# A change to a kernel

A Trainium2 kernel in raw Bass. Each change is traced through the code before it is run; then its result is given, and at the end why.

## The inputs

From the reference program:

~~~python
kernel_name = 'mk_seq_postln_d4_jaxref_r8_66d21c'
~~~

The reference program's inputs, by name, type and shape:

~~~text
L0_attn_tokens: float32 [8, 256, 128]
L0_attn_norm_w: float32 [128]
L0_attn_a: float32 [16, 64, 64]
L0_attn_b: float32 [16, 8, 64]
L0_attn_c: float32 [16, 64, 8]
L0_attn_skip: float32 [16, 8]
L0_attn_w_out: float32 [128, 128]
L0_attn_b_out: float32 [128]
L0_ffn_router_w: float32 [8, 128]
L0_ffn_w1: float32 [8, 128, 256]
L0_ffn_w2: float32 [8, 256, 128]
L1_attn_latent_queries: float32 [1, 64, 16, 8]
L1_attn_W_k: float32 [128, 128]
L1_attn_W_v: float32 [128, 128]
L1_attn_W_g: float32 [1024, 128]
L1_attn_W_p: float32 [128, 128]
L1_ffn_gate_w: float32 [64, 128]
L1_ffn_gate_bias: float32 [64]
L1_ffn_eg_w: float32 [64, 64, 128]
L1_ffn_eu_w: float32 [64, 64, 128]
L1_ffn_ed_w: float32 [64, 128, 64]
L1_ffn_sg_w: float32 [128, 128]
L1_ffn_su_w: float32 [128, 128]
L1_ffn_sd_w: float32 [128, 128]
L2_attn_Wq: float32 [128, 128]
L2_attn_Wk: float32 [128, 128]
L2_attn_Wv: float32 [128, 256]
L2_attn_Wg: float32 [128, 256]
L2_attn_Wgk: float32 [128, 4]
L2_attn_bgk: float32 [4]
L2_attn_Wo: float32 [256, 128]
L2_attn_gnorm_w: float32 [64]
L2_ffn_router_w: float32 [160, 128]
L2_ffn_expert_bias: float32 [160]
L2_ffn_w_gate: float32 [160, 64, 128]
L2_ffn_w_down: float32 [160, 128, 64]
L2_ffn_w_gate_shared: float32 [64, 128]
L2_ffn_w_down_shared: float32 [128, 64]
L3_attn_ln1_w: float32 [6, 128]
L3_attn_ln1_b: float32 [6, 128]
L3_attn_wq: float32 [6, 128, 128]
L3_attn_wk: float32 [6, 128, 128]
L3_attn_wv: float32 [6, 128, 128]
L3_attn_wo: float32 [6, 128, 128]
L3_attn_bo: float32 [6, 128]
L3_attn_ln2_w: float32 [6, 128]
L3_attn_ln2_b: float32 [6, 128]
L3_attn_w1: float32 [6, 128, 512]
L3_attn_w2: float32 [6, 512, 128]
L3_ffn_router_prob: float32 [4, 256, 4]
L3_ffn_norm_w: float32 [128]
L3_ffn_norm_b: float32 [128]
L3_ffn_q_w: float32 [128, 128]
L3_ffn_q_b: float32 [128]
L3_ffn_k_w: float32 [128, 128]
L3_ffn_k_b: float32 [128]
L3_ffn_v_w: float32 [128, 128]
L3_ffn_v_b: float32 [128]
L3_ffn_o_w: float32 [128, 128]
L3_ffn_o_b: float32 [128]
~~~

## The kernel

This version passes the check below. Parts that the changes do not touch are left out, as marked.

~~~python
from contextlib import ExitStack
import numpy as np
import concourse.bass as bass
from concourse import mybir
STAGES = '01234567'
F32 = mybir.dt.float32
BF16 = mybir.dt.bfloat16
F16 = mybir.dt.float16
ALU = mybir.AluOpType
ACT = mybir.ActivationFunctionType
AX = mybir.AxisListType
B, T, C = 8, 256, 128
N = B * T
P = 128
NT = N // P
NQ = 4
QW = N // NQ
LN_EPS = 1e-5
LN2 = 0.6931471805599453
QUARTER = T // 4
class Sems:
    def __init__(self, nc):
        self.nc, self.n, self.held = nc, 0, []
    def new(self, *names):
        out = []
        for name in names:
            guard = self.nc.semaphore(f"{name}_{self.n}")
            out.append(guard.__enter__())
            self.held.append((guard, out[-1]))
            self.n += 1
        return out if len(out) > 1 else out[0]
# ... lines 32 to 41 left out
        for guard, _ in self.held:
# ... lines 43 to 46 left out
class Norm:
    def __init__(self, nc, S, ctx):
        def sb(name, shape):
            return ctx.enter_context(nc.sbuf_tensor(f"nm_{name}{S.sems.n}", shape, F32))
        self.nc, self.S = nc, S
        self.stats, self.mv = sb("stat", [P, NT, 6]), sb("mv", [P, NT, 2])
        self.logv, self.rstd, self.shifts = sb("lg", [P, NT]), sb("rs", [P, NT]), sb("sh", [P, NT])
        self.rows = sb("x", [P, NT, C])
        self.rows_in, self.stats_s, self.aggr_s, self.log_s, self.rstd_s, self.shift_s, self.normed_act, self.normed_dve, \
            self.back, self.copied, self.high_s, self.whole = S.sems.new(
                *(f"nm_{n}" for n in ("rows_in", "stats", "aggr", "log", "rstd", "shift", "normed_act", "normed_dve", "back",
                                      "copied", "high", "whole")))
    SEQ = (0, 2, 1, 3)
    def cut(self, g):
        return slice(g * QW, (g + 1) * QW)
    def tiles(self, g):
        return slice(4 * g, 4 * g + 4)
    def full(self, engine, g):
        engine.wait_ge(self.copied, g + 1)
    def ready(self, engine, g):
        engine.wait_ge(self.whole, g + 1)
    def tensor(self, pe):
        nc, S, ps = self.nc, self.S, self.S.psum
        for g in self.SEQ:
            for j in range(4):
                i = 4 * g + j
                last = nc.tensor.transpose(ps[:, g, j * C:(j + 1) * C], S.rT[:, i * P:(i + 1) * P], S.ident[:])
            last.then_inc(self.rows_in, 1)
        for g in range(NQ):
            if g % 2 == 0:
# ... lines 77 to 82 left out
    def vector(self, dve):
        nc, S, ps, mv = self.nc, self.S, self.S.psum, self.mv
# ... lines 85 to 94 left out
        def shift(n):
            tiles = self.tiles(self.SEQ[n])
            dve.wait_ge(self.rstd_s, n + 1)
            nc.vector.scalar_tensor_tensor(out=self.shifts[:, tiles], in0=mv[:, tiles, 0], scalar=-1.0,
                                           in1=self.rstd[:, tiles], op0=ALU.mult, op1=ALU.mult).then_inc(self.shift_s, 1)
        def normalise(n):
            g = self.SEQ[n]
            dve.wait_ge(self.rstd_s, n + 1)
            for i in range(4 * g, 4 * g + 4):
                last = nc.vector.tensor_scalar(self.rows[:, i, :], ps[:, g, i % 4 * C:(i % 4 + 1) * C], mv[:, i, 0:1],
                                               self.rstd[:, i:i + 1], ALU.subtract, ALU.mult)
            last.then_inc(self.normed_dve, 1)
        statistics(0)
        statistics(1)
        shift(0)
        statistics(2)
        shift(1)
        statistics(3)
        normalise(2)
# ... lines 114 to 124 stand in the diff
        def scale(n):
            tiles = self.tiles(self.SEQ[n])
            act.wait_ge(self.aggr_s, n + 1)
            nc.scalar.activation(self.logv[:, tiles], self.mv[:, tiles, 1], ACT.Ln, bias=S.eps_ap(LN_EPS))\
                .then_inc(self.log_s, 1)
            act.wait_ge(self.log_s, n + 1)
            nc.scalar.activation(self.rstd[:, tiles], self.logv[:, tiles], ACT.Exp, scale=-0.5).then_inc(self.rstd_s, 1)
        def normalise(n):
            g = self.SEQ[n]
            act.wait_ge(self.shift_s, n + 1)
            for i in range(4 * g, 4 * g + 4):
                last = nc.scalar.activation(self.rows[:, i, :], ps[:, g, i % 4 * C:(i % 4 + 1) * C], ACT.Identity,
                                            bias=self.shifts[:, i:i + 1], scale=self.rstd[:, i:i + 1])
            last.then_inc(self.normed_act, 1)
        scale(0)
        scale(1)
        normalise(0)
# ... lines 142 to 153 stand in the diff
    W = GP * B
    HALF = N // 2
    ps = S.psum
    with ExitStack() as ctx:
        def sb(name, shape, dt=F32):
            return ctx.enter_context(nc.sbuf_tensor(name, shape, dt))
        rows = sb("rn_rows", [P, NT, C])
# ... lines 161 to 169 left out
        s_hi = sb("rn_s_hi", [P, 2 * K, NP * B], F16)
        s_lo = sb("rn_s_lo", [P, 2 * K, NP * B], F16)
        xn_hi = sb("rn_xn_hi", [P, N], F16)
        xn_lo = sb("rn_xn_lo", [P, N], F16)
        xs = sb("rn_xs", [96, 4, N], F16)
        b_s = sb("rn_bs", [96, NP, P], F16)
        w_parts = sb("rn_weights", [P, 4, NP, P], F16)
# ... lines 177 to 184 left out
        id_got, idb_got, a_got, b_got, c_got, o_got = S.sems.new(
            "load_ident", "load_identb", "rnn_a_got", "rnn_b_got", "rnn_c_got", "rnn_o_got")
        kept_got, cols_got = S.sems.new("kept_got", "load_cols")
        later_full, later_hi, later_lo = S.sems.new("rnn_later_full", "rnn_later_hi", "rnn_later_lo")
        kept = [name for name in S.kept if not name.endswith(("_hi", "_lo"))]
        rows_got = [S.sems.new(f"load_rows{g}") for g in range(4)]
        xs_got = [S.sems.new(f"rnn_xs_got{g}") for g in range(4)]
        raw_up, base_s, sq_s, std_s, rstd_s, xr_s, rows_s = S.sems.new(
            "rms_raw_up", "rms_base", "rms_sq", "rms_std", "rms_rstd", "rms_scaled", "rms_rows_up")
        xhi_s, xn_s, xlo_s, at_s, athi_s, atlo_s, bhi_s, b_s_done, chi_s, c_done = S.sems.new(
            "rnn_xn_hi", "rnn_xn", "rnn_xn_lo", "rnn_at", "rnn_at_hi", "rnn_at_lo", "rnn_b_hi", "rnn_b_split",
            "rnn_c_hi", "rnn_c_split")
        mm_done = S.sems.new("rnn_mm_first", "rnn_mm_second")
        hi_done = S.sems.new("rnn_hi_first", "rnn_hi_second")
        full_done = S.sems.new("rnn_full_first", "rnn_full_second")
        lo_done = S.sems.new("rnn_lo_first", "rnn_lo_second")
        outs_ready, outs_used, y_ready, eps_s = S.sems.new("rnn_outs_ready", "rnn_outs_used", "l0_y_ready", "eps_set")
# ... lines 202 to 360 left out
        def _(act):
# ... lines 362 to 369 left out
            nc.scalar.activation(sd[:], ms[:], ACT.Sqrt, bias=S.eps_ap(1e-4), scale=1.0 / C).then_inc(std_s, 1)
# ... lines 371 to 373 left out
            nc.scalar.activation(by_parity(xn_hi, 0), turned_rows(4), ACT.Identity, scale=norm_w).then_inc(xhi_s, 1)
            nc.scalar.activation(by_time(xnT, 0), turned_rows(4), ACT.Identity, scale=norm_w).then_inc(xn_s, 1)
# ... lines 376 to 389 left out
        def _(dve):
# ... lines 391 to 399 left out
            nc.vector.reciprocal(rs[:], sd[:]).then_inc(rstd_s, 1)
# ... lines 401 to 410 left out
            def outs(w):
                dve.wait_ge(outs_ready, w + 1)
                cut = slice(w * K * B, (w + 1) * K * B)
                nc.vector.scalar_tensor_tensor(out=outsT[:, cut], in0=xnT[:, cut], scalar=skip, in1=out_bank(w),
                                               op0=ALU.mult, op1=ALU.add).then_inc(outs_used, 1)
            for t in range(T):
                for g in range(2):
                    dve.wait_ge(full_done[g], t + 1)
                    cut = slice(g * W, (g + 1) * W)
# ... lines 420 to 425 left out
            for g in range(NQ):
                dve.wait_ge(y_ready, g + 1)
                cut = slice(g * QW, (g + 1) * QW)
                nc.vector.tensor_tensor(rT_v[:, g * 64:(g + 1) * 64], base[:, cut].rearrange("p (t b) -> p t b", b=B),
                                        ps[:, g, :].rearrange("p (t b) -> p t b", b=B), ALU.add)
SENTINEL, TAKEN = -1e30, -2e30
class Router:
    def __init__(self, nc, S, ctx, norm, tag, E, EX, rows, w_router, top_k, score, weigh, bias=None, groups=None):
        def sb(name, shape, dt=F32):
            return ctx.enter_context(nc.sbuf_tensor(f"{tag}_{name}", shape, dt))
        self.norm = norm
# ... lines 437 to 453 stand in the diff
        h, c, q = self.turns[n]
# ... lines 455 to 493 stand in the diff
                act.wait_ge(self.biased, h + 1)
                nc.scalar.activation(self.sc[:, halves[h], 0:E], self.raw[:, halves[h], :], ACT.Sigmoid)\
                    .then_inc(self.exp_s, 1)
        if self.weigh == "softmax":
# ... lines 498 to 532 stand in the diff
                step(nc.vector.tensor_copy(want[:, self.halves[h], 0:k], self.top[:, self.halves[h], 0:k]))
            for i in tiles:
                last = nc.vector.match_replace(into[:, i, :], want[:, i, :], values[:, i, :], taken)
            step(last)
# ... lines 537 to 585 stand in the diff
        scores(0)
# ... lines 587 to 601 stand in the diff
    HB = 2 * UB
    NB = 3 if gated else 4
    ON_POOL = () if gated else ()
    ON_DVE = tuple(n for n in range(NQ) if n not in ON_POOL)
    ps = S.psum
    acc = [ps[:, n, :] for n in range(NQ)]
    gate_done, up_done, act_done, hu_done, hw_done, hi_done, lo_dve, lo_pool, down_done, split_hi, split_done, \
        split_start = S.sems.new(*(f"{tag}_{n}" for n in ("gate", "up", "act", "hu", "hw", "hi", "lo_dve", "lo_pool", "down",
                                                          "split_hi", "split", "split_start")))
    slot_got = [S.sems.new(f"{tag}_slot{s}") for s in range(UB)]
    comb_got = [S.sems.new(f"{tag}_comb_got{s}") for s in range(UB)]
    loaded = S.sems.new(f"{tag}_loaded")
    x_hi, x_lo = S.x_hi, S.x_lo
    def sb(name, shape, dt):
        return ctx.enter_context(nc.sbuf_tensor(f"{tag}_{name}", shape, dt))
    comb = sb("comb", [P, UB, N], F32)
    stage = sb("stage", [P, UB, COLS], F32)
    w_hi, w_lo = sb("whi", [P, UB, COLS], F16), sb("wlo", [P, UB, COLS], F16)
    h = sb("h", [P, 2, QW], F32) if gated else None
    hw_pool = sb("hwp", [P, NQ, QW], F32)
    hw_hi, hw_lo = sb("hwhi", [P, HB, QW], F16), sb("hwlo", [P, HB, QW], F16)
    warm = sb("warm", [P, 1], F32)
    def open_sums():
        for n in range(NQ):
            nc.tensor.matmul(acc[n], S.ident[:], S.xT[:, n * QW:(n + 1) * QW], start=True, stop=False,
# ... lines 627 to 635 left out
    def each_body(engine, body):
        body(fixed, lambda each: each, True)
        with engine.Fori(0, U // UB - 1) as j:
            body(lambda unit, per, more: j * (UB * per) + ((UB + unit) * per + more),
                 lambda each: j * each + 2 * each, False)
    def wait_low(engine, at, k):
        s, n = k // NQ, k % NQ
        lo, own = (lo_pool, ON_POOL) if n in ON_POOL else (lo_dve, ON_DVE)
        engine.wait_ge(lo, at(s, len(own), own.index(n) + 1))
    with nc.Block(no_gpsimd_drain=True) as block:
        @block.sync
        def _(sp):
            def spread(row, s):
                many = 2 if halves else 1
                sp.dma_start(comb[:, s, :], route.rows[bass.ds(row, many)].unsqueeze(0)
                             .broadcast_to([P // many, many, N])).then_inc(comb_got[s], 16)
            for s in range(UB):
                sp.dma_start(stage[:, s, :], weights[s]).then_inc(slot_got[s], 16)
            for dst, src in loads:
                sp.dma_start(dst, src).then_inc(loaded, 16)
            route.sync(sp)
            sp.wait_ge(route.stored, 16 * len(route.turns))
            for s in range(1 if halves else 0, UB):
                spread(2 * (s - 1) if halves else s // 2, s)
            with sp.Fori(0, U // UB - 1) as j:
                for s in range(UB):
                    sp.wait_ge(split_done, j * UB + (s + 1))
                    sp.dma_start(stage[:, s, :], weights[bass.ds(j * UB + (UB + s), 1)]
                                 .rearrange("u p c -> p (u c)")).then_inc(slot_got[s], 16)
                    sp.wait_ge(hw_done, j * (NQ * UB) + (NQ * s + NQ))
# ... lines 666 to 671 stand in the diff
            def low(at, k):
                pool.wait_ge(hi_done, at(k // NQ, NQ, k % NQ + 1))
                nc.gpsimd.tensor_tensor(hw_lo[:, k % HB, :], weighted(k), hw_hi[:, k % HB, :], ALU.subtract)\
                    .then_inc(lo_pool, 1)
            def body(at, turn, first):
                for s in range(UB):
# ... lines 678 to 693 left out
            for n, (full, hi, lo) in enumerate(later):
                nc.gpsimd.tensor_copy(hi, full).then_inc(split_hi, 1)
                pool.wait_ge(split_hi, U + n + 1)
                nc.gpsimd.tensor_tensor(lo, full, hi, ALU.subtract).then_inc(split_done, 1)
# ... lines 698 to 700 left out
        def _(pe):
# ... lines 702 to 715 left out
            def body(at, turn, first):
                for k in range(NQ * UB):
# ... lines 718 to 720 left out
                    if gated:
                        if not first or k > 0:
                            pe.wait_ge(act_done, at(s, NQ, n))
                        product(ps[:, 4, :], slice(0, P), s, n).then_inc(gate_done, 1)
# ... lines 725 to 730 left out
                    if gated:
                        product(bank(k), slice(P, 2 * P), s, n).then_inc(up_done, 1)
                    else:
                        product(bank(k), slice(0, P), s, n).then_inc(gate_done, 1)
# ... lines 735 to 742 left out
        def _(act):
# ... lines 744 to 746 left out
            def high(k):
                nc.scalar.activation(hw_hi[:, k % HB, :], weighted(k), ACT.Copy).then_inc(hi_done, 1)
# ... lines 749 to 789 left out
def moe(nc, S, tag, E, weights, rows, halves, func, gated, UB, later=(), loads=(), **routing):
    with ExitStack() as ctx:
        norm = Norm(nc, S, ctx)
        route = Router(nc, S, ctx, norm, f"{tag}r", E, rows.shape[0], rows, **routing)
# ... lines 794 to 807 left out
def pipeline(eng, n, lag, step, unroll=2, head=None):
# ... lines 809 to 818 left out
def wait(eng, sem, j, k, unroll=2):
# ... lines 820 to 828 left out
def products(nc, out, lhs, rhs, first=True, last=True, skip=False):
    (a_hi, a_lo), (b_hi, b_lo) = lhs, rhs
    nc.tensor.matmul(out, a_hi, b_hi, start=first, stop=False, skip_group_check=skip)
    nc.tensor.matmul(out, a_hi, b_lo, start=False, stop=False, skip_group_check=skip)
    return nc.tensor.matmul(out, a_lo, b_hi, start=False, stop=last, skip_group_check=skip)
def l1_attn(nc, S, A):
    H, L, D, CH = 16, 64, 8, 128
    NCH = T // CH
    NP = H // 2
    VW = 2 * D + 2
    SC = D ** -0.5
    PARTS = 2 * H
    ps = S.psum
    w_hi, w_lo, rope, mask, own, at_hi, at_lo, rows, neg_k, neg_g = (
        S.kept["la_" + n] for n in ("hi", "lo", "rope", "mask", "own", "ath", "atl", "rows", "negk", "negg"))
    with ExitStack() as ctx:
        def sb(name, shape, dt=F32):
            return ctx.enter_context(nc.sbuf_tensor(name, shape, dt))
# ... lines 847 to 851 left out
        norm = Norm(nc, S, ctx)
        G_AT, Q_AT = 4 * P, 4 * P + H * L
        k_up, v_up, v_clear, v_high, v_on, rope_s = S.sems.new("la_kup", "la_vup", "la_vclear", "la_vhigh", "la_von", "la_rope")
        with (nc.sbuf_tensor("la_kc", [P, 2, 512], F32) as kc,
              nc.sbuf_tensor("la_kr", [P, 2, 512], F32) as kr,
# ... lines 857 to 929 left out
        rec, rec_own = sb("lb_rec", [P, H]), sb("lb_recown", [P, H, 2])
# ... lines 931 to 933 left out
        s_up, max_s, neg_hi_s, neg_s, neg_up, neg_on, t_up, exp_s, high_s, low_s, o_up, rec_s, own_s = S.sems.new(
# ... lines 935 to 956 left out
        def _(pe):
# ... lines 958 to 971 left out
            def turned(u):
                pe.wait_ge(neg_on, u + 1)
                for m in range(2):
                    wait(pe, high_s, 2 * (u - 1) + m + 1)
                    out = ps[:, 4 + m, :]
                    if u < B:
                        products(nc, out, (key(k_hi, u), key(k_lo, u)), cols(Q_AT + m * 512, 512), last=False, skip=True)
                    for c in range(4):
                        part = out[:, c * P:(c + 1) * P]
                        if u < B:
                            last = nc.tensor.matmul(part, neg_k[:, 4 * m + c, :], rows[:, u % 2, :], start=False,
                                                    stop=(c == 3), skip_group_check=True)
                        else:
                            products(nc, part, cols(G_AT + (4 * m + c) * P), (S.x_hi[:, token(u - B)], S.x_lo[:, token(u - B)]),
                                     last=False)
                            last = nc.tensor.matmul(part, neg_g[:, 4 * m + c, :], rows[:, u % 2, :], start=False, stop=True)
                    last.then_inc(t_up, 1)
            def values(u):
# ... lines 990 to 995 left out
                for c in range(NP):
# ... lines 997 to 999 left out
                    if u < B:
                        right, width = [t[:, u, c].rearrange("p n d -> p (n d)") for t in (v_hi, v_lo)], NCH * VW
                    else:
                        right, width = [t[:, (u - B) // 2, c, :] for t in (at_hi, at_lo)], VW
# ... lines 1004 to 1027 left out
        def _(act):
            for s in range(STEPS):
# ... lines 1030 to 1037 left out
                if (u := unit(s, 1)) is not None:
                    wait(act, o_up, u - 1)
                    for m in range(2):
                        half = slice(m * 512, (m + 1) * 512)
# ... lines 1042 to 1046 left out
        def _(pool):
            for s in range(STEPS):
                if (u := unit(s, 1)) is not None:
                    for m in range(2):
                        half = slice(m * 512, (m + 1) * 512)
# ... lines 1052 to 1067 left out
        def _(dve):
            for s in range(STEPS):
# ... lines 1070 to 1088 left out
                if (u := unit(s, 3)) is not None:
                    dve.wait_ge(o_up, u + 1)
                    if u < B:
                        sums = ps[:, VALUES, 0:NP * NCH * VW].rearrange("p (c n d) -> p c n d", c=NP, n=NCH)
                        scale = rec[:].rearrange("p (c n) -> p c n", n=NCH)
# ... lines 1094 to 1103 left out
                    else:
                        i = u - B
                        sums = ps[:, VALUES, 0:NP * VW].rearrange("p (c d) -> p c d", c=NP)
                        scale = rec[:].rearrange("p (c h) -> p c h", h=2)
# ... lines 1108 to 1113 left out
def l2_attn(nc, S, A):
# ... lines 1115 to 1118 left out
    ps = S.psum
    WN = 2 * P + 2 * HV + H
    with ExitStack() as ctx:
        def sb(name, shape, dt):
            return ctx.enter_context(nc.sbuf_tensor(name, shape, dt))
# ... lines 1124 to 1142 left out
        norm = Norm(nc, S, ctx)
# ... lines 1144 to 1146 left out
        with (nc.sbuf_tensor("lg_z", [P, NT, H], F32) as z,
              nc.sbuf_tensor("lg_abs", [P, NT, H], F32) as za,
              nc.sbuf_tensor("lg_e", [P, NT, H], F32) as e,
              nc.sbuf_tensor("lg_l", [P, NT, H], F32) as lg,
# ... lines 1151 to 1205 left out
            def _(act):
                def parts(n):
                    cut = slice(n * QW, (n + 1) * QW)
                    act.wait_ge(qk_up, n + 1)
                    for h in range(H):
                        r = slice(h * DK, (h + 1) * DK)
                        nc.scalar.activation(q_hi[r, h, cut], ps[r, n, :], ACT.Copy)
                    nc.scalar.activation(k_hi[:, cut], ps[:, 4 + n, :], ACT.Copy).then_inc(qk_hi, 1)
# ... lines 1214 to 1232 left out
            def _(dve):
                def parts(n):
                    cut = slice(n * QW, (n + 1) * QW)
                    dve.wait_ge(qk_hi, n + 1)
                    for h in range(H):
                        r = slice(h * DK, (h + 1) * DK)
                        nc.vector.tensor_tensor(q_lo[r, h, cut], ps[r, n, :], q_hi[r, h, cut], ALU.subtract)
                    nc.vector.tensor_tensor(k_lo[:, cut], ps[:, 4 + n, :], k_hi[:, cut], ALU.subtract).then_inc(qk_lo, 1)
# ... lines 1241 to 1274 left out
        with (nc.sbuf_tensor("lh_d", [P, 2, PAIRS], F32) as d,
              nc.sbuf_tensor("lh_at", [P, 2, PAIRS], F32) as at,
              nc.sbuf_tensor("lh_athi", [P, 4, PAIRS], F16) as at_hi,
              nc.sbuf_tensor("lh_logs", [P, NT, H], F32) as logs,
              nc.sbuf_tensor("lh_rs", [P, NT, H], F32) as rs,
              nc.sbuf_tensor("lh_onhi", [P, NQ, 2, QW], F16) as on_hi,
              nc.sbuf_tensor("lh_onlo", [P, NQ, 2, QW], F16) as on_lo,
              nc.sbuf_tensor("lh_atlo", [P, 4, PAIRS], F16) as at_lo,
              nc.Block(no_gpsimd_drain=True) as block):
            STEPS = B * H + 13
            def quarter(k, lag):
# ... lines 1286 to 1348 left out
                def step(k):
                    if live(0, k, B * H):
                        wait(act, gs_up, k + 1)
                        wait(act, at_s, k - 1)
                        seq, h = k // H, k % H
                        for a, (lo, hi) in enumerate(((0, T), (T, PAIRS))):
                            mine = neg_G[:, a, bass.ds(seq, 1), h:h + 1].rearrange("p b h -> p (b h)")
                            last = nc.scalar.activation(d[:, k % 2, lo:hi], ps[:, k % 2, lo:hi], ACT.Exp, bias=mine)
                        last.then_inc(exp_s, 1)
                    if live(0, k - 1, B * H):
                        wait(act, at_s, k)
                        wait(act, o_up, k - 4)
                        nc.scalar.activation(at_hi[:, (k - 1) % 4, :], at[:, (k - 1) % 2, :], ACT.Copy).then_inc(hi_s, 1)
                    if k % H == 3 and live(0, k - 4, B * H):
                        b = (k - 4) // H
                        wait(act, o_up, H * (b + 1))
                        wait(act, og_s, b - 1)
                        nc.scalar.activation(sq[:, b % 2, :], ps[:, 4 + b % 2, :], ACT.Square).then_inc(sq_s, 1)
                    if (n := quarter(k, 12)) is not None:
                        four = slice(4 * n, 4 * n + 4)
                        act.wait_ge(og_s, 2 * n + 2)
                        nc.scalar.activation(logs[:, four, :], ms[:, four, :], ACT.Ln, bias=S.eps_ap(1e-5), scale=1.0 / DV).then_inc(ln_s, 1)
                        act.wait_ge(ln_s, n + 1)
                        nc.scalar.activation(rs[:, four, :], logs[:, four, :], ACT.Exp, scale=-0.5).then_inc(rs_s, 1)
                    if (n := quarter(k, 16)) is not None:
                        act.wait_ge(t_up, n + 1)
                        nc.scalar.activation(on_hi[:, n], ps[:, 6:8, :], ACT.Copy).then_inc(t_hi, 1)
# ... lines 1376 to 1379 left out
                def step(k):
                    if live(0, k - 1, B * H):
                        c = (k - 1) % 2
                        wait(dve, exp_s, k)
                        wait(dve, sc_up, k)
                        wait(dve, lo_s, k - 2)
                        nc.vector.scalar_tensor_tensor(out=at[:, c, :], in0=ps[:, 2 + c, 0:PAIRS], scalar=DK ** -0.5,
                                                       in1=d[:, c, :], op0=ALU.mult, op1=ALU.mult).then_inc(at_s, 1)
                    if live(0, k - 2, B * H):
                        wait(dve, hi_s, k - 1)
                        nc.vector.tensor_tensor(at_lo[:, (k - 2) % 4, :], at[:, k % 2, :], at_hi[:, (k - 2) % 4, :],
                                                ALU.subtract).then_inc(lo_s, 1)
                    if k % H == 3 and live(0, k - 4, B * H):
                        b = (k - 4) // H
                        wait(dve, sq_s, b + 1)
                        two = slice(b * TB, (b + 1) * TB)
                        nc.vector.tensor_reduce(ms[:, two, :].rearrange("p i h -> p (i h)"),
                                                sq[:, b % 2, :].rearrange("p (i v) -> p i v", v=DV), AX.X, ALU.add)
                        nc.vector.tensor_tensor(og[:, two, :].rearrange("p i v -> p (i v)"), ps[:, 4 + b % 2, :],
                                                gate[:, two, :].rearrange("p i v -> p (i v)"), ALU.mult).then_inc(og_s, 1)
                    if (n := quarter(k, 17)) is not None:
                        dve.wait_ge(t_hi, n + 1)
                        nc.vector.tensor_tensor(on_lo[:, n], ps[:, 6:8, :], on_hi[:, n], ALU.subtract).then_inc(t_lo, 1)
                    if (n := quarter(k, 20)) is not None:
                        cut = slice(n * QW, (n + 1) * QW)
                        dve.wait_ge(y_up, n + 1)
                        nc.vector.tensor_tensor(S.rT[:, cut], S.xT[:, cut], ps[:, 6, :], ALU.add).then_inc(r_s, 1)
# ... lines 1407 to 1409 left out
def l3(nc, S, A, out):
    DEPTH = A["lj_w"].shape[0]
    H, DH, FF = 8, 16, 4
    HG = 4 * H
# ... lines 1414 to 1416 left out
    ps = S.psum
    with ExitStack() as ctx:
        def sb(name, shape, dt=F32):
            return ctx.enter_context(nc.sbuf_tensor(name, shape, dt))
# ... lines 1421 to 1426 left out
        rows, rows2 = sb("lj_rows", [P, N]), x0
# ... lines 1428 to 1435 left out
        y, x_hi, x_lo, xT = S.rT, S.x_hi, S.x_lo, S.xT
        in_rows, in_stats, in_aggr, in_log, in_rstd, in_normed, in_back, in_y, in_hi, in_lo = [
            S.sems.new(f"la_{n}", f"lb_{n}") for n in ("rows", "stats", "aggr", "log", "rstd", "normed", "back", "y", "hi", "lo")]
# ... lines 1439 to 1452 left out
        def turns():
# ... lines 1454 to 1458 left out
        def cut(g, width=QW):
# ... lines 1460 to 1464 left out
        def whole(layer, n):
# ... lines 1466 to 1662 left out
        def _(act):
            fill, step_on = ffn.scalar(act)
            nc.scalar.preload_act_table_set("natural_log_exp_and_others")
            def turn(g, layer, step):
                top, low = home(g)
                tiles = cut(g, 4)
                at = norm_at(layer, step, "rs")
                if at:
                    s, m = at
                    act.wait_ge(in_aggr[s], nth(m, g))
                    if layer == DEPTH:
                        nc.scalar.activation(logv[:, tiles], mv[:, tiles, 1], ACT.Ln, bias=S.eps_ap(LN_EPS ** 2),
                                             scale=1.0 + LN_EPS).then_inc(in_log[s], 1)
# ... lines 1676 to 1744 left out
        def _(dve):
            fill, step_on = ffn.vector(dve)
            def turn(g, layer, step):
                top, low = home(g)
                tiles, pair = cut(g, 4), cut(g, 2)
# ... lines 1750 to 1828 left out
def l3_ffn(nc, S, A, out, ctx, spare, spare_q, spare_c, rows, x_on, y_on_in, res_on, nth):
    H, DH, E = 8, 16, 4
    HG, QT = H // 4, T // E
# ... lines 1832 to 1834 left out
    ps = S.psum
    QUADS = B * HG
    PAIRS = 2 * QUADS
    def sb(name, shape, dt=F32):
        return ctx.enter_context(nc.sbuf_tensor(name, shape, dt))
# ... lines 1840 to 1850 left out
    logs, rec = (spare_q[:, n * HG * T:(n + 1) * HG * T] for n in (2, 3))
# ... lines 1852 to 1870 left out
    x2_s, fin_stats, fin_aggr, fin_log, fin_rstd, fin_dve, fin_pool, stored = S.sems.new(*(f"lq_{n}" for n in (
# ... lines 1872 to 1897 left out
    def tensor(pe):
# ... lines 1899 to 1947 left out
        def step(s):
# ... lines 1949 to 1999 left out
            if (b := batch(s, 10)) is not None:
# ... lines 2001 to 2003 left out
                for n in range(E):
                    for a in range(HG if n == 0 else 1):
                        cut = slice(a * T + n * QT, a * T + (n + 1) * QT)
                        half, tile = slice(n % 2 * QT, (n % 2 + 1) * QT), slice(T + n // 2 * P, T + (n // 2 + 1) * P)
# ... lines 2008 to 2055 left out
    def gpsimd(pool):
        def fill(m, kind, n, bank):
            pass
        def step(s):
            if (b := batch(s, 2)) is not None:
                cut = slice(b * T, (b + 1) * T)
                pool.wait_ge(res_on, nth(0, b // 2))
                nc.gpsimd.tensor_tensor(rows[:, cut], rows[:, cut], y_b[:], ALU.add).then_inc(x2_s, 1)
            if (b := batch(s, 8)) is not None and b < B - 1:
                pool.wait_ge(rec_s, b + 1)
                wait(pool, o_hi_s, b)
                nc.gpsimd.tensor_tensor(o[:], u_sb[:, b % 2].rearrange("p a t -> p (a t)"), rec[:], ALU.mult).then_inc(o_s, 1)
            if (b := batch(s, 9)) is not None and b < B - 1:
                pool.wait_ge(o_hi_s, b + 1)
                nc.gpsimd.tensor_tensor(o_lo[:], o[:], o_hi[:], ALU.subtract).then_inc(o_lo_s, 1)
            if (b := batch(s, 11)) is not None and b < B - 1:
                pool.wait_ge(fin_rstd, b + 1)
                for i in range(TB):
                    tile = rows[:, b * T + i * P:b * T + (i + 1) * P]
                    last = nc.gpsimd.tensor_scalar(tile, tile, mv[:, b % 2, i, 0:1], rstd[:, b % 2, i:i + 1],
                                                   ALU.subtract, ALU.mult)
                last.then_inc(fin_pool, 1)
        return fill, step
    def vector(dve):
# ... lines 2080 to 2100 left out
        def step(s):
            if (p := pair(s)) is not None:
# ... lines 2103 to 2107 left out
                if p % 2:
                    n = p // 2
                    full = neg[:, n % 2].rearrange("p r i -> p i r")
# ... lines 2111 to 2148 left out
    def store(sp):
        tiles = out.rearrange("b (i p) c -> b p i c", p=P)
# ... lines 2151 to 2161 left out
def build(nc, A, out):
    S = State()
    S.sems = Sems(nc)
    S.eps = [LN_EPS, 1e-4, 1.0, LN_EPS ** 2, LN2]
    with (nc.psum_tensor("ps", [P, 8, 512], F32) as ps,
          nc.sbuf_tensor("xT", [P, N], F32) as xT,
          nc.sbuf_tensor("rT", [P, N], F32) as rT,
          nc.sbuf_tensor("x_hi", [P, N], F16) as x_hi,
          nc.sbuf_tensor("x_lo", [P, N], F16) as x_lo,
          nc.sbuf_tensor("ident", [P, P], F32) as ident,
          nc.sbuf_tensor("identb", [P, P], BF16) as identb,
          nc.sbuf_tensor("epsilons", [P, 5], F32) as epsilons,
          nc.sbuf_tensor("kept_m2_router", [P, 160], F32) as m2_router,
          nc.sbuf_tensor("kept_m2_bias", [P, 160], F32) as m2_bias,
          ExitStack() as early, ExitStack() as late):
        S.kept = {"m2_router": m2_router, "m2_bias": m2_bias}
# ... lines 2178 to 2186 left out
        S.psum, S.xT, S.rT, S.ident, S.identb, S.epsilons = ps, xT, rT, ident, identb, epsilons
        S.x_hi, S.x_lo = x_hi, x_lo
        S.eps_ap = lambda e: epsilons[:, S.eps.index(e):S.eps.index(e) + 1]
        S.one = S.eps_ap(1.0)
# ... lines 2191 to 2201 left out
def layout(I):
# ... lines 2203 to 2243 left out
    turned = w_k.reshape(64, 2, P)[:, ::-1].reshape(P, P)
# ... lines 2245 to 2263 left out
    rows = np.zeros((P, 2, P), f)
# ... lines 2265 to 2292 left out
    def first(w, n, both=False):
# ... lines 2294 to 2318 left out
    I = {k: np.asarray(v) for k, v in inputs.items()}
# ... lines 2320 to 2326 left out
    for name, rows in (("m0_shares", 8), ("m1_shares", 64), ("m2_shares", 160)):
# ... lines 2328 to 2332 left out
~~~

## The check

Each version is built for the chip and then run in the instruction-level simulator with its race detector on. The run must end, and the outputs must be finite and agree with the reference within bounds. A version can fail by a data race, a semaphore race, a deadlock, NaN or inf, wrong values, a read of memory that it has not written, or a refusal by the build. The simulator fills memory that was never written with NaN and refuses most reads of bytes that still belong to an earlier tile.

## Change 1, to the kernel above

~~~diff
--- before.py
+++ after.py
@@ -114,11 +114,8 @@
         normalise(3)
         for g in range(NQ):
             cut = self.cut(g)
-            dve.wait_ge(self.copied, g + 1)
-            if g % 2:
-                nc.vector.tensor_copy(S.x_hi[:, cut], S.xT[:, cut]).then_inc(self.high_s, 1)
-                dve.wait_ge(self.high_s, g // 2 + 1)
-            nc.vector.tensor_tensor(S.x_lo[:, cut], S.xT[:, cut], S.x_hi[:, cut], ALU.subtract).then_inc(self.whole, 1)
+            dve.wait_ge(self.high_s, g + 1)
+            nc.vector.tensor_tensor(S.x_lo[:, cut], ps[:, NQ + g, :], S.x_hi[:, cut], ALU.subtract).then_inc(self.whole, 1)
     def scalar(self, act):
         nc, S, ps = self.nc, self.S, self.S.psum
         nc.scalar.preload_act_table_set("natural_log_exp_and_others")
@@ -142,12 +139,13 @@
         scale(2)
         scale(3)
         normalise(1)
-        for g in range(NQ):
+        for g, copy in ((0, False), (1, False), (0, True), (2, False), (1, True), (3, False), (2, True), (3, True)):
             cut = self.cut(g)
             act.wait_ge(self.back, g + 1)
-            if g % 2 == 0:
-                nc.scalar.activation(S.x_hi[:, cut], ps[:, NQ + g, :], ACT.Copy)
-            nc.scalar.activation(S.xT[:, cut], ps[:, NQ + g, :], ACT.Copy).then_inc(self.copied, 1)
+            if copy:
+                nc.scalar.activation(S.xT[:, cut], ps[:, NQ + g, :], ACT.Copy).then_inc(self.copied, 1)
+            else:
+                nc.scalar.activation(S.x_hi[:, cut], ps[:, NQ + g, :], ACT.Copy).then_inc(self.high_s, 1)
 def l0_attn(nc, S, A):
     NP, GP, K = 8, 4, 16
     NW = T // K
@@ -437,17 +435,20 @@
         self.nc, self.S, self.E, self.EX, self.rows, self.w_router, self.top_k = nc, S, E, EX, rows, w_router, top_k
         self.score, self.weigh, self.bias, self.groups = score, weigh, bias, groups
         self.chunks = [slice(c, min(c + P, EX)) for c in range(0, EX, P)]
-        self.turns = [(h, c, q) for h in range(2) for c in range(len(self.chunks)) for q in range(2)]
+        self.turns = [(h, c, q) for h in range(2) for q in range(2) for c in range(len(self.chunks))]
         self.wr, self.bias_sb = w_router, bias
+        self.wr_hi, self.wr_lo = sb("wrhi", [P, E], F16), sb("wrlo", [P, E], F16)
+        self.per = 4 if 4 * E <= 512 else 2
         self.sc, self.raw, self.replaced = sb("sc", [P, NT, E + 8]), sb("raw", [P, NT, E]), sb("rep", [P, NT, E + 8])
         self.top, self.want = sb("top", [P, NT, 8]), sb("want", [P, NT, 8])
         self.gsc, self.gmask = sb("gsc", [P, NT, 16]), sb("gmask", [P, NT, 8])
         self.total, self.rec = sb("sum", [P, NT]), sb("rec", [P, NT])
         self.comb, self.combT = sb("comb", [P, NT, EX]), sb("combT", [P, len(self.chunks), N])
         self.logits, self.score_s, self.step_s, self.biased, self.exp_s, self.weighed, self.scaled, \
-            self.comb_up, out_dve, out_act, self.stored, self.scaled_dve = S.sems.new(
+            self.comb_up, out_dve, out_act, self.stored, self.wr_high, self.wr_low, self.mixed = S.sems.new(
                 *(f"{tag}_{n}" for n in ("logits", "score", "step", "biased", "exp", "weighed", "scaled",
-                                         "comb_up", "comb_out_dve", "comb_out_act", "comb_stored", "scaled_dve")))
+                                         "comb_up", "comb_out_dve", "comb_out_act", "comb_stored", "wr_high", "wr_low",
+                                         "mixed")))
         self.comb_out = [out_dve, out_act]
         self.halves = [slice(0, NT // 2), slice(NT // 2, NT)]
     def turned(self, n):
@@ -455,39 +456,60 @@
         rows = self.chunks[c].stop - self.chunks[c].start
         at = (2 * h + q) * QW
         return self.combT[0:rows, c, at:at + QW], self.S.psum[0:rows, 4 + n % 4, :], self.rows[self.chunks[c], at:at + QW]
+    def owner(self, n):
+        return 0 if self.turns[n][0] == 1 and n % 2 == 0 else 1
+    def turned_out(self, engine, n):
+        engine.wait_ge(self.comb_out[self.owner(n)], sum(self.owner(m) == self.owner(n) for m in range(n + 1)))
     def tensor(self, pe, seed):
-        nc, ps, E = self.nc, self.S.psum, self.E
+        nc, S, ps, E, per = self.nc, self.S, self.S.psum, self.E, self.per
+        pe.wait_ge(self.wr_low, 1)
         for i in range(NT):
+            b, tile = i // per, slice(i * P, (i + 1) * P)
             if i % 4 == 0:
-                self.norm.full(pe, i // 4)
-            last = nc.tensor.matmul(ps[:, i // 2, (i % 2) * E:(i % 2 + 1) * E], self.S.xT[:, i * P:(i + 1) * P],
-                                    self.wr[:], start=True, stop=True)
-            if i % 2:
+                self.norm.ready(pe, i // 4)
+            if i % per == 0 and b >= NQ:
+                self.norm.full(pe, b - NQ)
+            last = products(nc, ps[:, b, (i % per) * E:(i % per + 1) * E], (S.x_hi[:, tile], S.x_lo[:, tile]),
+                            (self.wr_hi[:], self.wr_lo[:]))
+            if i % per == per - 1:
                 last.then_inc(self.logits, 1)
-        pe.wait_ge(self.score_s, NT // 2)
+        pe.wait_ge(self.score_s, NT // per)
+        self.norm.full(pe, NQ - 1)
         seed()
         for n, (h, c, q) in enumerate(self.turns):
             cols = self.chunks[c]
-            if (h, q) == (1, 1):
-                pe.wait_ge(self.scaled_dve, 1)
-            else:
-                pe.wait_ge(self.scaled, 2 * h + q + 1)
+            pe.wait_ge(self.mixed, 2 * h + q + 1)
             if n >= 4:
-                pe.wait_ge(self.comb_out[n % 2], (n - 4) // 2 + 1)
+                self.turned_out(pe, n - 4)
             for j in range(4):
                 last = nc.tensor.transpose(ps[0:cols.stop - cols.start, 4 + n % 4, j * P:(j + 1) * P],
                                            self.comb[:, 8 * h + 4 * q + j, cols], self.S.ident[:])
             last.then_inc(self.comb_up, 1)
-        for engine in range(2):
-            pe.wait_ge(self.comb_out[engine], len(self.turns) // 2)
+        for n in range(len(self.turns) - 4, len(self.turns)):
+            self.turned_out(pe, n)
     def scalar(self, act):
         nc, ps, E = self.nc, self.S.psum, self.E
         halves = self.halves
+        per = self.per
+        def scale(h):
+            if self.weigh == "softmax":
+                return
+            act.wait_ge(self.weighed, h + 1)
+            for i in range(h * NT // 2, (h + 1) * NT // 2):
+                last = nc.scalar.activation(self.raw[:, i, :], self.sc[:, i, 0:E], ACT.Copy, scale=self.rec[:, i:i + 1])
+                if i % 4 == 3:
+                    last.then_inc(self.scaled, 1)
+        def bring(n):
+            out, turned, _ = self.turned(n)
+            if self.owner(n) == 1:
+                act.wait_ge(self.comb_up, n + 1)
+                nc.scalar.activation(out, turned, ACT.Copy).then_inc(self.comb_out[1], 1)
         if self.score != "bias_sigmoid":
-            for b in range(NT // 2):
+            for b in range(NT // per):
                 act.wait_ge(self.logits, b + 1)
                 dst = self.raw if self.score == "sigmoid_bias" else self.sc
-                nc.scalar.activation(dst[:, 2 * b:2 * b + 2, 0:E], ps[:, b, 0:2 * E].rearrange("p (i e) -> p i e", e=E),
+                nc.scalar.activation(dst[:, per * b:per * (b + 1), 0:E],
+                                     ps[:, b, 0:per * E].rearrange("p (i e) -> p i e", e=E),
                                      ACT.Sigmoid if self.score == "sigmoid_bias" else ACT.Copy).then_inc(self.score_s, 1)
         else:
             for h in range(2):
@@ -498,35 +520,37 @@
             for h in range(2):
                 act.wait_ge(self.biased, h + 1)
                 nc.scalar.activation(self.raw[:, halves[h], :], self.raw[:, halves[h], :], ACT.Exp).then_inc(self.exp_s, 1)
-        for h in range(2):
-            act.wait_ge(self.weighed, h + 1)
-            for i in range(h * NT // 2, NT // 2 + 4 * h):
-                last = nc.scalar.activation(self.comb[:, i, 0:E], self.comb[:, i, 0:E], ACT.Copy, scale=self.rec[:, i:i + 1])
-                if i % 4 == 3:
-                    last.then_inc(self.scaled, 1)
-        for n in range(len(self.turns)):
-            out, turned, rows = self.turned(n)
-            if n % 2:
-                act.wait_ge(self.comb_up, n + 1)
-                nc.scalar.activation(out, turned, ACT.Copy).then_inc(self.comb_out[1], 1)
+        scale(0)
+        bring(0)
+        bring(1)
+        scale(1)
+        for n in range(2, len(self.turns)):
+            bring(n)
+    def gpsimd(self, pool):
+        nc = self.nc
+        nc.gpsimd.tensor_copy(self.wr_hi[:], self.wr[:]).then_inc(self.wr_high, 1)
+        pool.wait_ge(self.wr_high, 1)
+        nc.gpsimd.tensor_tensor(self.wr_lo[:], self.wr[:], self.wr_hi[:], ALU.subtract).then_inc(self.wr_low, 1)
     def sync(self, sp):
         for n in range(len(self.turns)):
             out, _, rows = self.turned(n)
-            sp.wait_ge(self.comb_out[n % 2], n // 2 + 1)
+            self.turned_out(sp, n)
             sp.dma_start(rows, out).then_inc(self.stored, 16)
     def vector(self, dve):
         nc, ps, E, top_k = self.nc, self.S.psum, self.E, self.top_k
         sc, raw, comb = self.sc, self.raw, self.comb
+        per, many = self.per, NT // self.per // 2
         count = [0]
         def step(ins):
             count[0] += 1
             ins.then_inc(self.step_s, 1)
             dve.wait_ge(self.step_s, count[0])
-        def choose(h, values, width, k, taken, into):
-            tiles = range(h * NT // 2, (h + 1) * NT // 2)
-            for i in tiles:
+        def highest(h, values, width):
+            for i in range(h * NT // 2, (h + 1) * NT // 2):
                 last = nc.vector.max(self.top[:, i, :], values[:, i, 0:width])
             step(last)
+        def mark(h, values, k, taken, into):
+            tiles = range(h * NT // 2, (h + 1) * NT // 2)
             want = self.top
             if k < 8:
                 want = self.want
@@ -537,49 +561,59 @@
         def scores(h):
             half = self.halves[h]
             if self.score == "bias_sigmoid":
-                for b in range(4 * h, 4 * h + 4):
+                for b in range(h * many, (h + 1) * many):
                     dve.wait_ge(self.logits, b + 1)
-                    last = nc.vector.tensor_tensor(raw[:, 2 * b:2 * b + 2, :],
-                                                   ps[:, b, 0:2 * E].rearrange("p (i e) -> p i e", e=E),
-                                                   self.bias_sb[:].unsqueeze(1).broadcast_to([P, 2, E]), ALU.add)\
+                    nc.vector.tensor_tensor(raw[:, per * b:per * (b + 1), :],
+                                            ps[:, b, 0:per * E].rearrange("p (i e) -> p i e", e=E),
+                                            self.bias_sb[:].unsqueeze(1).broadcast_to([P, per, E]), ALU.add)\
                         .then_inc(self.score_s, 1)
-                dve.wait_ge(self.score_s, 4 * h + 4)
+                dve.wait_ge(self.score_s, (h + 1) * many)
                 nc.vector.tensor_copy(self.total[:, half], raw[:, half, 0]).then_inc(self.biased, 1)
             elif self.score == "sigmoid_bias":
-                dve.wait_ge(self.score_s, 4 * h + 4)
+                dve.wait_ge(self.score_s, (h + 1) * many)
                 step(nc.vector.tensor_tensor(raw[:, half, :], raw[:, half, :],
                                              self.bias_sb[:].unsqueeze(1).broadcast_to([P, NT // 2, E]), ALU.add))
                 by_group = raw[:, half, :].rearrange("p i (g e) -> p i g e", g=8)
                 step(nc.vector.tensor_reduce(self.gsc[:, half, 0:8], by_group, AX.X, ALU.max))
-                choose(h, self.gsc, 8, self.groups, TAKEN, self.replaced[:, :, 0:16])
+                highest(h, self.gsc, 8)
+                mark(h, self.gsc, self.groups, TAKEN, self.replaced[:, :, 0:16])
                 step(nc.vector.tensor_tensor(self.gmask[:, half, :], self.replaced[:, half, 0:8], self.gsc[:, half, 0:8],
                                              ALU.not_equal))
                 step(nc.vector.tensor_tensor(sc[:, half, 0:E].rearrange("p i (g e) -> p i g e", g=8), by_group,
                                              self.gmask[:, half, :].unsqueeze(3).broadcast_to([P, NT // 2, 8, E // 8]),
                                              ALU.mult))
             else:
-                dve.wait_ge(self.score_s, 4 * h + 4)
+                dve.wait_ge(self.score_s, (h + 1) * many)
         def weights(h):
             half = self.halves[h]
             if self.score == "bias_sigmoid":
                 dve.wait_ge(self.exp_s, h + 1)
             chosen, values, total = comb[:, half, 0:E], sc[:, half, 0:E], self.total[:, half]
             if self.weigh == "softmax":
-                choose(h, sc, E, top_k, TAKEN, self.replaced)
+                highest(h, sc, E)
+                mark(h, sc, top_k, TAKEN, self.replaced)
                 nc.vector.tensor_tensor(chosen, self.replaced[:, half, 0:E], values, ALU.not_equal)
                 nc.vector.tensor_tensor(raw[:, half, :], values, self.top[:, half, 0:1].broadcast_to([P, NT // 2, E]),
                                         ALU.subtract).then_inc(self.biased, 1)
                 dve.wait_ge(self.exp_s, h + 1)
                 step(nc.vector.tensor_tensor(chosen, chosen, raw[:, half, :], ALU.mult))
                 step(nc.vector.tensor_reduce(total, chosen, AX.X, ALU.add))
-                nc.vector.reciprocal(self.rec[:, half], total).then_inc(self.weighed, 1)
+                step(nc.vector.reciprocal(self.rec[:, half], total))
+                nc.vector.tensor_tensor(chosen, chosen, self.rec[:, half].unsqueeze(2).broadcast_to([P, NT // 2, E]), ALU.mult)\
+                    .then_inc(self.mixed, 2)
             else:
-                choose(h, sc, E, top_k, 0.0, self.replaced)
-                nc.vector.tensor_tensor(chosen, values, self.replaced[:, half, 0:E], ALU.subtract)
+                highest(h, sc, E)
                 step(nc.vector.tensor_reduce(total, self.top[:, half, 0:top_k], AX.X, ALU.add))
                 small, factor = self.weigh
                 step(nc.vector.tensor_scalar(total, total, small, 1.0 / factor, ALU.add, ALU.mult))
                 nc.vector.reciprocal(self.rec[:, half], total).then_inc(self.weighed, 1)
+                mark(h, sc, top_k, 0.0, self.replaced)
+                for q in range(2):
+                    quarter = slice(8 * h + 4 * q, 8 * h + 4 * q + 4)
+                    dve.wait_ge(self.scaled, 2 * h + q + 1)
+                    nc.vector.scalar_tensor_tensor(out=comb[:, quarter, 0:E], in0=self.replaced[:, quarter, 0:E], scalar=0.0,
+                                                   in1=raw[:, quarter, :], op0=ALU.is_equal, op1=ALU.mult)\
+                        .then_inc(self.mixed, 1)
         nc.vector.memset(sc[:, :, E:], SENTINEL)
         nc.vector.memset(self.gsc[:, :, 8:], SENTINEL)
         step(nc.vector.memset(self.want[:, :, :], SENTINEL))
@@ -587,15 +621,11 @@
         scores(1)
         weights(0)
         weights(1)
-        quarter = slice(NT - 4, NT)
-        dve.wait_ge(self.weighed, 2)
-        nc.vector.tensor_tensor(comb[:, quarter, 0:E], comb[:, quarter, 0:E],
-                                self.rec[:, quarter].unsqueeze(2).broadcast_to([P, 4, E]), ALU.mult)\
-            .then_inc(self.scaled_dve, 1)
-        for n in range(0, len(self.turns), 2):
-            out, turned, _ = self.turned(n)
-            dve.wait_ge(self.comb_up, n + 1)
-            nc.vector.tensor_copy(out, turned).then_inc(self.comb_out[0], 1)
+        for n in range(len(self.turns)):
+            if self.owner(n) == 0:
+                out, turned, _ = self.turned(n)
+                dve.wait_ge(self.comb_up, n + 1)
+                nc.vector.tensor_copy(out, turned).then_inc(self.comb_out[0], 1)
 def experts_phase(nc, S, ctx, tag, weights, halves, func, gated, UB, norm, route, later=(), loads=()):
     U, _, COLS = weights.shape
     LAG = NQ
@@ -666,6 +696,7 @@
                     spread(j * (2 * UB) + 2 * (UB + s - 1) if halves else j * (UB // 2) + (UB + s) // 2, s)
         @block.gpsimd
         def _(pool):
+            route.gpsimd(pool)
             norm.ready(pool, NQ - 1)
             if halves:
                 nc.gpsimd.memset(comb[:, 0, :], 1.0).then_inc(comb_got[0], 16)
~~~

### Trace

1. The diff in order.
 - `Norm.vector`: the `copied` wait and the odd-g `x_hi` copy go. `x_lo` now reads `ps[:, NQ + g, :]` after `high_s >= g + 1`.
 - `Norm.scalar`: `x_hi` (inc `high_s`) and `xT` (inc `copied`) are separate turns in a staggered order over banks 4 to 7.
 - `Router.__init__`: turns run (h, q, c); new `wr_hi`, `wr_lo`, `per`, `wr_high`, `wr_low`, `mixed`; `scaled_dve` goes.
 - `owner`, `turned_out`: new ownership of the `combT` evacuation.
 - `Router.tensor`: split-precision logits, `per` tiles per bank, new waits.
 - `Router.scalar`: `scale`, `bring`. `Router.gpsimd`: splits the router weights.
 - `sync`, `vector`: `highest`/`mark`, mixing by `is_equal`. `experts_phase`: calls `route.gpsimd(pool)`.

2. Norm counts. The (g, copy) list gives hi0, hi1, xT0, hi2, xT1, hi3, xT2, xT3. `high_s` goes 1, 2, 3, 4 for g = 0, 1, 2, 3, and `copied` goes 1 to 4 in g order. Waits on `g + 1` therefore name the right item. `act.wait_ge(self.back, g + 1)` is already met whenever g falls back. VectorE takes one PSUM operand and one SBUF operand for `x_lo`, which is legal.

3. Does anything keep ScalarE and VectorE off the same bank? For g = 0 VectorE reads bank 4, all 128 partitions, once `high_s` is 1. ScalarE goes on to bank 5 (hi1) and then to `activation(S.xT[:, 0:512], ps[:, 4, :])`. The only wait before xT0 is `back >= 1`, met long before. Nothing links `whole` 1 to xT0, in either direction. For g = 3, hi3 is followed by xT2 and then xT3 on bank 7, with lo3 equally free. The Trainium skill's PSUM page says that two engines on one bank and quadrant at once raise a collision, ScalarE reads with VectorE reads included. By the skill's cost table, hi1 takes about (172+512)/1.2 = 570 ns and lo0 about (120+512)/0.96 = 658 ns. The stagger does not clearly separate xT0 from lo0. This pair stays open.

4. What did the removed wait carry? Previously `dve.wait_ge(self.copied, g + 1)` stood before `.then_inc(self.whole, 1)`, so `ready(g)` meant that ScalarE had finished both reads of bank 4+g. Now `whole` implies only `high_s`. A consumer that waits `ready(g)` and has TensorE write bank 4+g is no longer ordered after xT copy g.

5. Router as such a consumer. With `per` = 4 (E = 8 or 64) logits use banks 0 to 3. TensorE's back transposes precede them in its program, but their gating waits sit in left-out lines 77-82. With `per` = 2 (E = 160, 2E = 320 columns) i = 8 gives b = 4 and waits `ready(2)` and `full(0)`; i = 10 waits `full(1)`; i = 12 waits `ready(3)` and `full(2)`; i = 14 waits `full(3)`. `full` means xT is copied, and `ready(2)` or `ready(3)` covers the lo reads: lo0 and lo1 for b = 4 and 5, lo2 and lo3 for b = 6 and 7. The router closes its own use of banks 4 to 7. `norm.full(self, NQ - 1)`, issued as `self.norm.full(pe, NQ - 1)`, stands before `seed()` reads xT.

6. Other consumers of `Norm`: `l1_attn` and `l2_attn` also build `Norm(nc, S, ctx)`, and the diff does not touch them. In `l2_attn`, ScalarE's `parts(n)` waits `qk_up >= n + 1` and reads `ps[:, 4 + n, :]` as the key projection of token quarter n. So TensorE writes bank 4+n from quarter n of the normalised tokens. Those TensorE lines (inside 1151-1205) are left out. If they wait on `ready(n)`, the operands x_hi and x_lo are complete, yet xT n may still be reading bank 4+n: for n = 0, ScalarE has hi1 between hi0 and xT0. A wait on `full` there would close it. No added line supplies one; the unseen wait cannot be settled.

7. Matmul groups. Each tile's three-matmul `products` starts and stops before the next tile's group in that bank. A later start clears the bits but keeps the finished data. Four tiles per bank are safe.

8. Router weights. `gpsimd` reads `wr` at once, splits with `wr_high`, then increments `wr_low`; TensorE waits `wr_low` 1. The load of `wr` and its wait are in left-out lines. The two F16 tiles add at most 2 × 320 = 640 bytes per partition, so growth is small.

9. Turns with one chunk: n = 0 to 3 are (0,q0), (0,q1), (1,q0), (1,q1); owners are 1, 1, 0, 1. `turned_out` thresholds are comb_out[1] 1, 2, then comb_out[0] 1, then comb_out[1] 3. With two chunks, n = 4 and 6 belong to VectorE, and n = 5 and 7 wait comb_out[1] at 5 and 6. At n = 4 TensorE waits for turn 0, comb_out[1] >= 1, before reusing bank 4. The last four waits cover all banks.

10. Can ScalarE and VectorE block each other? `scale(0)` needs `weighed` 1, which VectorE gives before waiting `scaled` 1 and 2. `mixed` reaches 2, TensorE turns 0 and 1, and `bring(0)` and `bring(1)` pass. Then `scale(1)` takes `weighed` 2 and gives `scaled` 3 and 4. No cycle. In softmax `mixed` rises by 2 per half, matching `2 * h + q + 1`; an increment above 1 on compute also stands on the passing `memset(...).then_inc(comb_got[0], 16)`.

11. Mixing values. `raw` becomes sc × rec, written only after `weighed`, when VectorE has finished its reads of that half. `replaced` is 0 for the chosen entries, so `is_equal` times `raw` gives the weight. For `sigmoid_bias` a masked group has sc = 0, hence raw = 0, and also contributes 0. `top`, `rec` and `replaced` pass through `step` or a cross-engine wait before use. The softmax reciprocal now has its own `step`. Values hold.

12. Weighing. Router semaphores, loops and arithmetic close. Two places stay open in `Norm`: lo(g) against xT(g) on one bank with no ordering, visible in the printed lines, and the weakened `whole`, on which the untouched attention phases may rest when they overwrite banks 4 to 7. Both are unordered PSUM accesses between engines. The forecast is a data race, with real doubt, since a checker may let two reads share a bank and the attention waits are unseen.

Verdict before the run: it fails with a data race (chance of passing: 42 in 100).

### Result

The version failed with a data race.

~~~text
PsumBankConflict: PSUM bank conflict (core 0): Activation READ(ps) and the earlier DVE READ(ps) both use PSUM bank 4, partitions 0-31, and nothing orders them: the earlier instruction is DVE instruction #603 and engine Activation is only synchronized with DVE instructions through #598.
Prior Instruction I-11530 : DVE TensorTensor wait:S[nm_high_58]>=1 out=[dt.float16@x_lo_set:[[2048, 128], [1, 512]]] in=[dt.float32@ps_set+2048:[[4096, 128], [1, 512]], dt.float16@x_hi_set:[[2048, 128], [1, 512]]] op=AluOpType.subtract  update:S[nm_whole_59]++1
Current Instruction I-11267 : ACT Activation wait:S[nm_back_56]>=1 out=[dt.float32@xT_set:[[2048, 128], [1, 512]]] in=[dt.float32@ps_set+2048:[[4096, 128], [1, 512]], 0, 1, 0] func=ActivationFunctionType.Copy  update:S[nm_copied_57]++1
~~~

## Trying a fix

Step 3 found this fault: DVE #603 is `x_lo` for g = 0, Activation's I-11267 the `xT` copy, both on bank 4, with DVE synchronized only through #598. Waiting on `copied` before `x_lo` orders them and, per step 4, makes `whole` cover both engines' reads.

~~~diff
--- before.py
+++ after.py
@@ -116,4 +116,5 @@
             cut = self.cut(g)
             dve.wait_ge(self.high_s, g + 1)
+            dve.wait_ge(self.copied, g + 1)
             nc.vector.tensor_tensor(S.x_lo[:, cut], ps[:, NQ + g, :], S.x_hi[:, cut], ALU.subtract).then_inc(self.whole, 1)
     def scalar(self, act):
~~~

Each `x_lo` now follows `xT` of its own bank, for all four g, and ScalarE waits for nothing in return, so no cycle arises. `ready` again implies that bank 4+g is free, and VectorE is again ordered after `xT`. A left-out consumer that waits only `full` before overwriting the bank could still meet the new PSUM read by VectorE, and a fault in the router may have been hidden. Passing is more likely than not. Chance of passing: 71 in 100.

The patched version failed with a data race.

~~~text
PsumBankConflict: PSUM bank conflict (core 0): PE WRITE(ps) and the earlier DVE READ(ps) both use PSUM bank 5, partitions 0-31, and nothing orders them: the earlier instruction is DVE instruction #1580 and engine PE is only synchronized with DVE instructions through #1579. Two engines may not access one 2048-byte PSUM bank within the same 32-partition quadrant at the same time, reads included and whether or not their bytes overlap (here partitions 0-127 on DVE and 0-127 on PE): the bank is one single-ported RAM per partition and the hardware does not arbitrate. On trn2 the NEFF runs to completion and NRT reports TRAINIUM_NC_ERROR_TYPE_PSUM_COLLISION (NRT_EXEC_COMPLETED_WITH_ERR, code 1004), a colliding read can return corrupted data and a colliding Activation or DVE write is mostly dropped; measured for every pairing of a PE write, an Activation read or write and a DVE read or write in one block, clean across quadrants and across banks. Order the two with a semaphore wait, or put them on different banks. (neuron-cc's scheduler fences such pairs, in a pass concourse does not run; Tile
~~~

### A second try, on top of the first

The first fault is gone; the patch fell short on the other side of the same read. The message, cut after "Tile", sets a PE write of bank 5 against DVE read #1580, with PE knowing DVE only through #1579. The likely read is `x_lo` for g = 1: the printed router has passed `ready(3)` before its turns or `ready(2)` before bank 5, so the writer is likely a left-out attention line. Before the change only ScalarE read banks 4 to 7 here, so a writer ordered through ScalarE's `copied` or later work sufficed; `copied` now precedes `x_lo`. The fault is the line's operand `ps[:, NQ + g, :]`. A repair must take VectorE off these banks. Reading `S.xT` after `copied` does so for every g, without touching unseen waits.

~~~diff
--- before.py
+++ after.py
@@ -117,5 +117,5 @@
             dve.wait_ge(self.high_s, g + 1)
             dve.wait_ge(self.copied, g + 1)
-            nc.vector.tensor_tensor(S.x_lo[:, cut], ps[:, NQ + g, :], S.x_hi[:, cut], ALU.subtract).then_inc(self.whole, 1)
+            nc.vector.tensor_tensor(S.x_lo[:, cut], S.xT[:, cut], S.x_hi[:, cut], ALU.subtract).then_inc(self.whole, 1)
     def scalar(self, act):
         nc, S, ps = self.nc, self.S, self.S.psum
~~~

`S.xT` holds the same fp32 values as the bank, and `copied >= g + 1` makes both it and `x_hi` complete. ScalarE is again the only reader of banks 4 to 7 here, so `full`, `ready` and any order through ScalarE free the bank as they did before the change. The count of `whole` is unaffected and no space is added. The remaining risk is that #1580 was some other read, or that a later router fault was hidden. Chance of passing: 80 in 100.

The patched version passed the check.

In this run the simulator reports no conflict; the patched version was not run on a chip. Only the operand of `x_lo` differs from the first patch, which bears out that #1580 was a read of that line, and `x_lo` no longer reads banks 4 to 7. The patch cures the fault but gives up computing `x_lo` from PSUM. Try 1's "with DVE synchronized only" should name Activation. Try 2's writer was a guess at left-out lines, and its "must" is too strong: putting each `xT` copy after its `x_lo` would order the two reads and make `copied` cover both.

## Why change 1 failed

By the message and the Trainium skill's PSUM page, two engines may not access one PSUM bank and quadrant unordered, reads included. Before the change VectorE's operands in this loop were in SBUF, so it did not read these banks here. The change made `x_lo` read `ps[:, NQ + g, :]` after `high_s`, while ScalarE's `xT` copy of the same bank waited only on `back`.

The first patch's run brought a second rule: a signal covers only accesses ordered before it. With `x_lo` reading PSUM after `copied`, that count no longer covers the bank's last read. That the PE writer took bank 5 through ScalarE's order is inferred, since its lines are left out. The second patch makes ScalarE the last reader again.

On a chip the skill reports that simultaneous ScalarE and VectorE reads of a bank raise `PSUM_COLLISION` and mostly return wrong data, so overlap would harm; whether these two overlap is not run.

The trace in hindsight. The forecast was right, and step 3 decided it: `back` does not order the engines. Step 4 is inexact in one detail: before the change ScalarE read bank 4+g twice only for even g, and once for odd g, where VectorE made `x_hi` from `S.xT`; its conclusion about `whole` stands. The result settles step 3's doubt and step 12's about a checker letting two reads share a bank. Step 6, on `l2_attn`, rested on left-out TensorE lines. The second message shows a TensorE write to one of these banks, but against a VectorE read, so it does not settle whether a consumer of `ready` could meet the `xT` copy. In the patched version `whole` follows `copied`, so a consumer using `ready` is ordered after the `xT` copy. Step 8's weight load also rested on left-out lines. Step 12's two open places leave out a third, to which the second message points: a writer that takes the bank after `copied` is not thereby ordered after VectorE's new read.

To carry over. When a consumer is moved from an SBUF copy to the PSUM bank itself, check that its read is ordered, in either direction, against every access that another engine still makes to that bank and quadrant, since two reads also collide, and that the waits by which a later writer takes the bank together cover all the reads.
